# A change to a kernel

A Trainium2 kernel in raw Bass. Each change is traced through the code before it is run; then its result is given, and at the end why.

## The inputs

From the reference program:

~~~python
kernel_name = 'mk_dlrm_tower_d1_rec_r8_f8fbd5'
~~~

The reference program's inputs, by name, type and shape:

~~~text
r_dense_x: float32 [512, 128]
ids: int32 [512, 26]
tbl_0: float32 [1000, 128]
tbl_1: float32 [1250, 128]
tbl_2: float32 [12500, 128]
tbl_3: float32 [125000, 128]
tbl_4: float32 [1250, 128]
tbl_5: float32 [1000, 128]
tbl_6: float32 [1250, 128]
tbl_7: float32 [1250, 128]
tbl_8: float32 [1000, 128]
tbl_9: float32 [12500, 128]
tbl_10: float32 [1250, 128]
tbl_11: float32 [12500, 128]
tbl_12: float32 [1000, 128]
tbl_13: float32 [12500, 128]
tbl_14: float32 [12500, 128]
tbl_15: float32 [1000, 128]
tbl_16: float32 [12500, 128]
tbl_17: float32 [12500, 128]
tbl_18: float32 [12500, 128]
tbl_19: float32 [1000, 128]
tbl_20: float32 [1250, 128]
tbl_21: float32 [1000, 128]
tbl_22: float32 [1250, 128]
tbl_23: float32 [1250, 128]
tbl_24: float32 [1000, 128]
tbl_25: float32 [1250, 128]
W_top1: float32 [479, 512]
b_top1: float32 [512]
W_top2: float32 [512, 256]
b_top2: float32 [256]
W_top3: float32 [256, 1]
~~~

## The kernel

This version passes the check below.

~~~python
from contextlib import ExitStack
from functools import partial
import concourse.bass as bass
from concourse import mybir
F32 = mybir.dt.float32
F32R = mybir.dt.float32r
I32 = mybir.dt.int32
ALU = mybir.AluOpType
ACT = mybir.ActivationFunctionType
P = 128
B, D = 512, 128
FIELDS = 26
VECS = FIELDS + 1
QUAD = 32
TILES = B // P
PICKED = [0, 5, 8, 12, 15, 19, 21, 24]
SMALL = 1000
ROWS_EACH = 8
PADDED = P * ROWS_EACH
HALF = ROWS_EACH // 2
QUARTERS = 4
K = len(PICKED)
BY_ACT = 2
BY_DVE = ROWS_EACH - BY_ACT
TURNS, ROWS_ONCE = 2, BY_DVE // 2
PACE_FROM, PACE = 2, 2
GATHERED = [f for f in range(FIELDS) if f not in PICKED]
AHEAD = K + 1
FRONT = 5
ORDER = [FIELDS] + PICKED[:FRONT - 1] + GATHERED[:2] + PICKED[FRONT - 1:] + GATHERED[2:]
PAIR = (FRONT, FRONT + 1)
DUPS = FRONT
SLOTS = DUPS + VECS
COLS = VECS - 1
GROUP = P // QUAD
HALVES = 2
COUPLES = P // 4
WIDE = 64
STEPS, EARLY = 5, 3
LATE = STEPS - EARLY
EARLY_COLS = VECS - GROUP * STEPS
LATE_COLS = EARLY_COLS + GROUP * EARLY
LOW_COLS = EARLY_COLS - 1
LOWS = [(3, 1), (2, 1 + EARLY)]
PAIR_ROW, PAIR_STEP = P - 1, STEPS - 1
def height(q, early):
    return DUPS + (EARLY_COLS + EARLY * (q + 1) - 1 if early else LATE_COLS + LATE * (q + 1) - 1)
SPARES = ([(q, height(q, True), QUAD - height(q, True), range(0, EARLY)) for q in range(GROUP)]
          + [(q, height(q, False), QUAD - height(q, False), range(EARLY, STEPS if q < GROUP - 1 else PAIR_STEP))
             for q in range(GROUP)])
def first_feature(n):
    at = 0
    for _, _, rows_each, js in SPARES[:n]:
        at = at + rows_each * len(js) if at < P else 0
    return min(at, P - SPARES[n][2] * len(SPARES[n][3]))
BLOCKS = [[5, 6], [11, 12, 13, 14], [15, 16, 17, 18], [19, 20, 21, 22], [23, 24, 25, 26]]
NB = len(BLOCKS)
TP = 2
FIRST = [("lookup", 0), ("block", 0, 0), ("lookup", 1), ("block", 0, 1), ("lookup", 2), ("block", 0, 2),
         ("lookup", 3), ("block", 0, 3), ("lookup", 4), ("block", 0, 4), ("lookup", 5), ("block", 1, 0),
         ("lookup", 6), ("block", 1, 1), ("lookup", 7), ("block", 1, 2)]
BY_ACT_BLOCKS = [(0, k) for k in range(NB)] + [(1, 0), (1, 1)]
LAST = TILES - 1
EARLY_BLOCKS = 3
def row_of(v):
    return v - FRONT if v in PAIR else v - AHEAD
WARM, WARM_IDS, WARM_ROWS = 5, 3, 4
WARM_SECOND, WARM_THIRD = 16, 6
N1, N2 = 512, 256
C1 = N1 // P
def build(nc, x_t, x_p, ids, picked_ids, picked_tables, tables, w1, b1, w2, b2, w3, out):
    ids_v = ids.rearrange("(p t) f -> p t f", t=TILES)
    with ExitStack() as ctx:
        def sb(name, shape, dt=F32):
            return ctx.enter_context(nc.sbuf_tensor(name, shape, dt))
        def pb(name, shape):
            return ctx.enter_context(nc.psum_tensor(name, shape, F32))
        def sem(name):
            return ctx.enter_context(nc.semaphore(name))
        row_no = sb("row_no", [P, ROWS_EACH])
        neg_row = sb("neg_row", [P, ROWS_EACH])
        ids_i = sb("ids_i", [K, B], I32)
        ids_r = sb("ids_r", [K, B], F32R)
        pick = sb("pick", [K, K, P], F32R)
        off = sb("off", [P, 2, B])
        tbl = sb("tbl", [P, K, ROWS_EACH, D])
        hot = sb("hot", [P, 2, ROWS_EACH, B], F32R)
        part = sb("part", [P, 2, 2, ROWS_EACH, D], F32R)
        ident = sb("ident", [P, P])
        idx = sb("idx", [P, TILES, FIELDS], I32)
        rows = sb("rows", [P, 2, VECS - AHEAD, D])
        found = sb("found", [D, AHEAD, B])
        xt = sb("xt", [D, 2, P, SLOTS])
        both = sb("both", [P, D])
        dot = sb("dot", [P, TILES])
        zt = sb("zt", [P, STEPS, TILES, P])
        w1_sb = sb("w1_sb", [P, STEPS, N1])
        w2_sb = sb("w2_sb", [P, C1, N2])
        w3_sb = sb("w3_sb", [P, N2])
        b1_sb = sb("b1_sb", [P, C1])
        b2_sb = sb("b2_sb", [P, N2])
        ones = sb("ones", [1, P])
        h1 = sb("h1", [P, C1, P])
        h2 = sb("h2", [P, N2])
        sums = sb("sums", [P, N2])
        y_sb = sb("y_sb", [P, TILES])
        tp = pb("tp", [P, TP, 4, P])
        gram = pb("gram", [P, COUPLES, WIDE])
        hid = pb("hid", [P, 2, 4, P])
        def ids_bank(i):
            n = COUPLES // 4
            return gram[:, n * i:n * (i + 1), :].rearrange("p g v -> p (g v)")
        def dve_ids(k):
            return ids_bank(k % 4)
        def act_ids(k):
            return ids_bank(k % 4 if k else 3)
        def ps2(t):
            place_of = hid[:, t % 2, 2:4, :] if t < LAST else tp[:, 0, 0:2, :]
            return place_of.rearrange("p a b -> p (a b)")
        def lookup_bank(k):
            return hid[:, k % 2, :, :].rearrange("d a b -> d (a b)")
        def chunk(t, c):
            return tp[:, 1, 0, :] if (t, c) == (LAST, 2) else hid[:, (t + c) % 2, c // 2, :]
        s_no = sem("row_no_ready")
        s_zero = sem("ident_zeroed")
        s_ident = sem("ident_ready")
        s_ones = sem("ones_ready")
        s_pick = sem("pick_ready")
        s_picked = sem("picked_ids_in")
        s_ids = sem("picked_ids_converted")
        s_spread = sem("ids_spread")
        s_first = sem("first_ids_spread_for_act")
        s_dot = sem("pair_product_ready")
        s_pair = [sem(f"pair_product_in_z_{t}") for t in range(TILES)]
        s_spare = sem("dense_rows_in")
        s_tbl = [sem(f"picked_table_in_{k}") for k in range(K)]
        s_hot = sem("one_hot_ready")
        s_off = sem("distance_ready")
        s_last = sem("last_one_hots_ready")
        s_hi = sem("high_part_ready")
        s_lo = sem("low_part_ready")
        s_look = sem("looked_up")
        s_found = sem("found_copied")
        s_idx = sem("idx_in")
        s_dense = sem("dense_in")
        s_xp = sem("looked_up_in_xt")
        s_rows = [[sem(f"rows_in_{i}_{k}") for k in range(NB)] for i in range(2)]
        s_end = [sem(f"last_row_in_{i}") for i in range(2)]
        s_w1 = sem("w1_in")
        s_w2 = sem("w2_in")
        s_small = sem("w3_and_biases_in")
        s_pool = sem("pool_passed")
        s_pace = sem("gather_begins")
        s_warm = sem("warmed_up")
        s_tr = [sem(f"transposed_in_bank_{i}") for i in range(TP)]
        s_xt = [sem(f"bank_{i}_in_xt") for i in range(TP)]
        s_gram = sem("gram_ready")
        s_main_a = sem("main_rows_copied_act")
        s_main_v = sem("main_rows_copied_dve")
        s_za = sem("z_copied_act")
        s_zv = sem("z_copied_dve")
        s_l1 = sem("layer1_ready")
        s_h1 = sem("h1_ready")
        s_l2 = sem("layer2_ready")
        s_sum = sem("bias_added")
        s_y = sem("y_ready")
        s_out = sem("out_written")
        block = ctx.enter_context(nc.Block())
        gathers = [16 * (len(blk) - (k == NB - 1)) for k, blk in enumerate(BLOCKS)]
        def place(t, k):
            n = NB * t + k
            return n % TP, n // TP + 1
        def xt_block(eng, copy, t, k):
            blk = BLOCKS[k]
            i, n = place(t, k)
            eng.wait_ge(s_tr[i], n)
            copy(xt[:, t % 2, :, DUPS + blk[0]:DUPS + blk[-1] + 1],
                 tp[:, i, 0:len(blk), :].rearrange("d f b -> d b f")).then_inc(s_xt[i], 1)
        def ahead(eng, copy, t, last):
            here = found[:, :, P * t:P * (t + 1)]
            copy(xt[:, t % 2, :, 0:2 * FRONT].rearrange("d b (o k) -> d b o k", o=2),
                 here[:, 0:FRONT, :].rearrange("d (o k) b -> d b o k", o=1).to_broadcast([D, P, 2, FRONT]))
            after = DUPS + FRONT + len(PAIR)
            return copy(xt[:, t % 2, :, after:after + last + 1 - FRONT],
                        here[:, FRONT:last + 1, :].rearrange("d k b -> d b k"))
        def mine(s, n, v0, v1):
            v = COLS * (s % 2)
            return gram[QUAD * s:QUAD * s + n, :, v + v0:v + v1].rearrange("p g v -> p v g")
        def z_early(copy, t, samples):
            for q in range(GROUP):
                n, v = height(q, True), EARLY_COLS - 1 + EARLY * q
                for s in samples:
                    last = copy(zt[QUAD * q:QUAD * q + n, 0:EARLY, t, QUAD * s:QUAD * (s + 1)],
                                mine(s, n, v, v + EARLY))
            return last
        def z_late(copy, t, samples):
            for q in range(GROUP):
                n, v = height(q, False), LATE_COLS - 1 + LATE * q
                for s in samples:
                    last = copy(zt[QUAD * q:QUAD * q + n, EARLY:STEPS, t, QUAD * s:QUAD * (s + 1)],
                                mine(s, n, v, v + LATE))
            return last
        def z_lows(copy, t, samples):
            for q, v in LOWS:
                for s in samples:
                    last = copy(zt[QUAD * q:QUAD * q + DUPS, 0:EARLY, t, QUAD * s:QUAD * (s + 1)],
                                mine(s, DUPS, v - 1, v - 1 + EARLY))
            return last
        def z_copies(eng, copy, t, samples, main_done, done, between=(), then=()):
            eng.wait_ge(s_gram, t + 1)
            z_early(copy, t, samples).then_inc(main_done, 1)
            for step in between:
                step()
            if t < LAST:
                z_late(copy, t, samples)
            for step in then:
                step()
            eng.wait_ge(main_done, t + 1)
            z_lows(copy, t, samples).then_inc(done, 1)
        def z_rest(eng, copy, samples, done):
            eng.wait_ge(s_gram, TILES + 1)
            z_late(copy, LAST, samples).then_inc(done, 1)
        @block.sync
        def _(sp):
            def table_load(k):
                sp.dma_start(tbl[:, k], picked_tables[k].rearrange("(p c) d -> p c d", c=ROWS_EACH)
                             ).then_inc(s_tbl[k], 16)
            sp.dma_start(idx[:, :, :], ids_v).then_inc(s_idx, 16)
            for k in range(3):
                table_load(k)
            sp.dma_start(found[:, 0, :], x_p).then_inc(s_dense, 16)
            for k in range(3, K):
                table_load(k)
            for to, small in ((w3_sb, w3.to_broadcast([P, N2])), (b1_sb, b1), (b2_sb, b2.to_broadcast([P, N2]))):
                sp.dma_start(to[:, :], small).then_inc(s_small, 16)
            for i, (q, r, rows_each, js) in enumerate(SPARES):
                n, m = first_feature(i), rows_each * len(js)
                sp.dma_start(zt[QUAD * q + r:QUAD * q + r + rows_each, js[0]:js[-1] + 1, :, :].rearrange("i j t b -> i j (t b)"),
                             x_t[n:n + m].rearrange("(i j) b -> i j b", j=len(js))).then_inc(s_spare, 16)
            for j in range(STEPS):
                sp.dma_start(w1_sb[:, j, :], w1[:, j, :]).then_inc(s_w1, 16)
            sp.dma_start(w2_sb[:, :, :], w2.rearrange("(c p) n -> p c n", p=P)).then_inc(s_w2, 16)
            for t in range(TILES):
                sp.wait_ge(s_dot, t + 1)
                for h in range(HALVES):
                    for a in range(2):
                        n, at = WIDE * h + QUAD * a, WIDE * h + a
                        sp.dma_start(zt[PAIR_ROW:PAIR_ROW + 1, PAIR_STEP, t, n:n + QUAD],
                                     dot[at:at + 2 * QUAD - 1:2, t:t + 1]).then_inc(s_pair[t], 16)
            sp.wait_ge(s_y, TILES)
            sp.dma_start(out.rearrange("(p t) o -> p (t o)", t=TILES), y_sb[:, :]).then_inc(s_out, 16)
            sp.wait_ge(s_out, 16)
        @block.gpsimd
        def _(pool):
            pool.memset(ident[:, :], 0.0).then_inc(s_zero, 1)
            pool.wait_ge(s_zero, 1)
            pool.affine_select(out=ident[:, :], in_=ident[:, :], compare_op=ALU.not_equal, fill=1.0,
                               base=0, pattern=[[-1, P]], channel_multiplier=1).then_inc(s_ident, 1)
            pool.iota(row_no[:, :], [[1, ROWS_EACH]], base=0, channel_multiplier=ROWS_EACH,
                      allow_small_or_imprecise_dtypes=True).then_inc(s_no, 1)
            pool.iota(neg_row[:, :], [[-1, ROWS_EACH]], base=0, channel_multiplier=-ROWS_EACH,
                      allow_small_or_imprecise_dtypes=True).then_inc(s_no, 1)
            pool.wait_ge(s_idx, 16)
            for t in range(TILES):
                for k, blk in enumerate(BLOCKS):
                    if t >= 2:
                        i, n = place(t - 2, k)
                        pool.wait_ge(s_tr[i], n)
                        if k == 0:
                            pool.wait_ge(s_dot, t - 1)
                        pool.sem_inc(s_pool, 1)
                    for p in blk:
                        f = ORDER[p]
                        n = (VECS - AHEAD) * t + row_of(p) - PACE_FROM
                        if n % PACE == 0 and n // PACE < TURNS * K:
                            pool.sem_inc(s_pace, 1)
                        pool.indirect_dma_start(
                            rows[:, t % 2, row_of(p), :], None, tables[f][:, :],
                            bass.IndirectOffsetOnAxis(ap=idx[:, t, f:f + 1], axis=0),
                        ).then_inc(s_end[t % 2] if p == VECS - 1 else s_rows[t % 2][k], 16)
        @block.scalar
        def _(act):
            def copy(dst, src):
                return act.activation(dst, src, ACT.Copy)
            def high_part(k, halves=(0, 1)):
                act.wait_ge(s_tbl[k], 16)
                if k >= 2:
                    act.wait_ge(s_look, k - 1)
                for n in halves:
                    half = slice(HALF * n, HALF * (n + 1))
                    copy(part[:, k % 2, 0, half], tbl[:, k, half]).then_inc(s_hi, 1)
            def squares(k):
                if k:
                    act.wait_ge(s_spread, k + 1)
                    act.wait_ge(s_last, k)
                else:
                    act.wait_ge(s_first, 1)
                for n, c in enumerate(range(BY_DVE, ROWS_EACH)):
                    act.activation(off[:, n, :], act_ids(k), ACT.Square, bias=neg_row[:, c:c + 1]).then_inc(s_off, 1)
            def last_one_hots(k):
                if k >= 2:
                    act.wait_ge(s_look, k - 1)
                for n, c in enumerate(range(BY_DVE, ROWS_EACH)):
                    act.wait_ge(s_off, BY_ACT * k + n + 1)
                    made = act.activation(hot[:, k % 2, c, :], off[:, n, :], ACT.Relu, bias=1.0, scale=-1.0)
                made.then_inc(s_last, 1)
            act.dma_start(ids_i[:, :], picked_ids).then_inc(s_picked, 16)
            act.wait_ge(s_picked, 16)
            copy(ids_r[:, :], ids_i[:, :]).then_inc(s_ids, 1)
            act.wait_ge(s_no, 2)
            high_part(0, (0,))
            squares(0)
            high_part(0, (1,))
            last_one_hots(0)
            squares(1)
            high_part(1)
            last_one_hots(1)
            squares(2)
            for step in FIRST:
                if step[0] == "block":
                    if step[1:] in BY_ACT_BLOCKS:
                        xt_block(act, copy, *step[1:])
                    continue
                k = step[1]
                act.wait_ge(s_look, k + 1)
                if k == K - 1:
                    copy(xt[:, 0, :, DUPS + len(PAIR) + K], lookup_bank(k)[:, 0:P]).then_inc(s_xp, 1)
                copy(found[:, k + 1, :], lookup_bank(k)).then_inc(s_found, 1)
                if k + 2 < K:
                    high_part(k + 2)
                    last_one_hots(k + 2)
                if k + 3 < K:
                    squares(k + 3)
                if k == K - 2:
                    act.wait_ge(s_dense, 16)
                    act.wait_ge(s_found, K - 1)
                    ahead(act, copy, 0, K - 1)
            act.wait_ge(s_small, 48)
            def relus(t, chunks):
                for c in chunks:
                    act.wait_ge(s_l1, C1 * t + (c + 1))
                    act.activation(h1[:, c, :], chunk(t, c), ACT.Relu, bias=b1_sb[:, c:c + 1]).then_inc(s_h1, 1)
            act.wait_ge(s_found, K)
            ahead(act, copy, 1, K).then_inc(s_xp, 1)
            z_copies(act, copy, 0, (0, 1), s_main_a, s_za, [partial(xt_block, act, copy, 1, 4)])
            ahead(act, copy, 2, K).then_inc(s_xp, 1)
            z_copies(act, copy, 1, (0, 1), s_main_a, s_za, [partial(relus, 0, (0, 1)), partial(xt_block, act, copy, 2, 1)],
                     [partial(relus, 0, (2, 3))])
            relus(1, range(C1))
            ahead(act, copy, 3, K).then_inc(s_xp, 1)
            z_copies(act, copy, 2, (0, 1), s_main_a, s_za)
            xt_block(act, copy, 3, 1)
            relus(2, (0, 1))
            z_copies(act, copy, LAST, (0, 1), s_main_a, s_za, [partial(relus, 2, (2, 3)), partial(xt_block, act, copy, LAST, 3)])
            xt_block(act, copy, LAST, 4)
            z_rest(act, copy, (0, 1), s_za)
            relus(LAST, range(C1))
        @block.vector
        def _(dve):
            dve.wait_ge(s_ident, 1)
            dve.tensor_copy(pick[:, :, :], ident[0:K, 0:K].rearrange("a (b o) -> a b o", o=1).to_broadcast([K, K, P])
                            ).then_inc(s_pick, 1)
            dve.memset(ones[:, :], 1.0).then_inc(s_ones, 1)
            dve.wait_ge(s_no, 2)
            def low_quarter(k, n):
                here = slice(n * ROWS_EACH // QUARTERS, (n + 1) * ROWS_EACH // QUARTERS)
                dve.wait_ge(s_hi, 2 * k + 1 + n // 2)
                dve.tensor_tensor(part[:, k % 2, 1, here], tbl[:, k, here], part[:, k % 2, 0, here],
                                  ALU.subtract).then_inc(s_lo, 1)
            def table(k):
                dve.wait_ge(s_spread, k + 1)
                if k:
                    dve.wait_ge(s_off, BY_ACT * (k + 1))
                if k >= 2:
                    dve.wait_ge(s_look, k - 1)
                for n in range(TURNS):
                    c = ROWS_ONCE * n
                    dve.wait_ge(s_pace, TURNS * k + n + 1)
                    dve.tensor_tensor(hot[:, k % 2, c:c + ROWS_ONCE, :],
                                      dve_ids(k).rearrange("p (o n) -> p o n", o=1).to_broadcast([P, ROWS_ONCE, B]),
                                      row_no[:, c:c + ROWS_ONCE].rearrange("p (c o) -> p c o", o=1).to_broadcast([P, ROWS_ONCE, B]),
                                      ALU.is_equal).then_inc(s_hot, 1)
                    low_quarter(k, 2 * n)
                    low_quarter(k, 2 * n + 1)
            def pair_product(t):
                dve.wait_ge(s_rows[t % 2][0], gathers[0] * (t // 2 + 1))
                if t:
                    dve.wait_ge(s_dot, t)
                dve.scalar_tensor_tensor(both[:, :], rows[:, t % 2, 0, :], 1.0, rows[:, t % 2, 1, :], ALU.mult, ALU.mult,
                                         accum_out=dot[:, t:t + 1]).then_inc(s_dot, 1)
            table(0)
            table(1)
            pair_product(0)
            for k in range(2, K):
                table(k)
            dve.wait_ge(s_small, 48)
            def results(t):
                dve.wait_ge(s_l2, t + 1)
                summed = ps2(t)
                if t < LAST:
                    dve.tensor_tensor(sums[:, :], ps2(t), b2_sb[:, :], ALU.add).then_inc(s_sum, 1)
                    dve.wait_ge(s_sum, t + 1)
                    summed = sums[:, :]
                dve.scalar_tensor_tensor(h2[:, :], summed, 0.0, w3_sb[:, :], ALU.max, ALU.mult,
                                         accum_out=y_sb[:, t:t + 1]).then_inc(s_y, 1)
            xt_block(dve, dve.tensor_copy, 1, 2)
            xt_block(dve, dve.tensor_copy, 1, 3)
            z_copies(dve, dve.tensor_copy, 0, (2, 3), s_main_v, s_zv)
            xt_block(dve, dve.tensor_copy, 2, 0)
            pair_product(1)
            pair_product(2)
            z_copies(dve, dve.tensor_copy, 1, (2, 3), s_main_v, s_zv)
            xt_block(dve, dve.tensor_copy, 2, 2)
            results(0)
            xt_block(dve, dve.tensor_copy, 2, 3)
            xt_block(dve, dve.tensor_copy, 2, 4)
            z_copies(dve, dve.tensor_copy, 2, (2, 3), s_main_v, s_zv)
            results(1)
            xt_block(dve, dve.tensor_copy, 3, 0)
            pair_product(3)
            xt_block(dve, dve.tensor_copy, 3, 2)
            z_copies(dve, dve.tensor_copy, LAST, (2, 3), s_main_v, s_zv)
            results(2)
            z_rest(dve, dve.tensor_copy, (2, 3), s_zv)
            results(LAST)
        @block.tensor
        def _(pe):
            def spread(k):
                if k >= 4:
                    pe.wait_ge(s_hot, TURNS * (k - 3))
                if k == 3:
                    pe.wait_ge(s_off, BY_ACT)
                pe.matmul(dve_ids(k), pick[:, k, :], ids_r[:, :], start=True, stop=True).then_inc(s_spread, 1)
            def lookup(k):
                i = k % 2
                if k >= 2:
                    pe.wait_ge(s_found, k - 1)
                for n in range(2):
                    for c in range(ROWS_EACH):
                        if n == 0 and c in (0, HALF):
                            pe.wait_ge(s_hi, 2 * k + 1 + c // HALF)
                        if (k, n, c) == (0, 0, ROWS_ONCE):
                            stay_warm(1, WARM_ROWS)
                        if n == 0 and c < BY_DVE and c % ROWS_ONCE == 0:
                            pe.wait_ge(s_hot, TURNS * k + 1 + c // ROWS_ONCE)
                        if n == 0 and c == BY_DVE:
                            pe.wait_ge(s_last, k + 1)
                        if n == 1 and c % (ROWS_EACH // QUARTERS) == 0:
                            pe.wait_ge(s_lo, QUARTERS * k + 1 + c * QUARTERS // ROWS_EACH)
                        last = pe.matmul(lookup_bank(k), part[:, i, n, c, :], hot[:, i, c, :],
                                         start=n == 0 and c == 0, stop=n == 1 and c == ROWS_EACH - 1)
                last.then_inc(s_look, 1)
            def transposes(t, k):
                i, n = place(t, k)
                pe.wait_ge(s_rows[t % 2][k], gathers[k] * (t // 2 + 1))
                if n > 1:
                    pe.wait_ge(s_xt[i], n - 1)
                for at, p in enumerate(BLOCKS[k]):
                    if p == VECS - 1:
                        pe.wait_ge(s_end[t % 2], 16 * (t // 2 + 1))
                    last = pe.transpose(tp[:, i, at, :], rows[:, t % 2, row_of(p), :], ident[:, :])
                last.then_inc(s_tr[i], 1)
            def blocks_in_xt(t, blocks):
                for k in blocks:
                    i, n = place(t, k)
                    pe.wait_ge(s_xt[i], n)
            def z_done(n):
                pe.wait_ge(s_za, n)
                pe.wait_ge(s_zv, n)
            def products(t, couples, v0, v1):
                for g in couples:
                    for h in range(HALVES):
                        b = 2 * (COUPLES * h + g)
                        last = pe.matmul(
                            gram[WIDE * h:WIDE * (h + 1), g, 0:2 * COLS].rearrange("p (a v) -> p a v", a=2)[:, :, v0 - 1:v1 - 1],
                            xt[:, t % 2, b:b + 2, :].rearrange("d a v -> d (a v)"), xt[:, t % 2, b:b + 2, DUPS + v0:DUPS + v1],
                            start=True, stop=True, tile_position=(0, WIDE * h))
                return last
            def layer1(t, c, steps):
                for j in steps:
                    last = pe.matmul(chunk(t, c), w1_sb[:, j, P * c:P * (c + 1)], zt[:, j, t, :],
                                     start=j == 0 and (t < LAST or c < 3), stop=j == STEPS - 1, skip_group_check=True)
                if steps[-1] == STEPS - 1:
                    last.then_inc(s_l1, 1)
            def bias2(t):
                pe.matmul(ps2(t), ones[0:1, :], b2_sb[0:1, :], start=True, stop=False, skip_group_check=True)
            def layer2(t, j):
                pe.wait_ge(s_h1, C1 * t + j + 1)
                last = pe.matmul(ps2(t), h1[:, j, :], w2_sb[:, j, :], start=j == 0 and t < LAST, stop=j == C1 - 1, skip_group_check=True)
                if j == C1 - 1:
                    last.then_inc(s_l2, 1)
            def stay_warm(bank, times):
                for _ in range(times):
                    pe.matmul(hid[:, bank, 2, :], ident[:, :], ident[:, :], start=True, stop=True, skip_group_check=True)
            pe.wait_ge(s_ident, 1)
            for n in range(WARM):
                last = pe.matmul(hid[:, 0, n % 4, :], ident[:, :], ident[:, :], start=True, stop=True)
            last.then_inc(s_warm, 1)
            pe.wait_ge(s_warm, 1)
            pe.wait_ge(s_pick, 1)
            pe.wait_ge(s_ids, 1)
            spread(0)
            pe.matmul(act_ids(0), pick[:, 0, :], ids_r[:, :], start=True, stop=True).then_inc(s_first, 1)
            spread(1)
            spread(2)
            stay_warm(1, WARM_IDS)
            for step in FIRST:
                if step[0] == "block":
                    transposes(*step[1:])
                    continue
                k = step[1]
                lookup(k)
                if k + 3 < K:
                    spread(k + 3)
            def ready_for_products(t, blocks):
                blocks_in_xt(t, blocks)
                pe.wait_ge(s_xp, t + 1)
            def ready_for_layer1(t):
                z_done(t + 1)
                pe.wait_ge(s_pair[t], 64)
            def chunks(t, some):
                for c in some:
                    if c == 1 and t:
                        pe.wait_ge(s_y, t)
                    if c >= 2:
                        pe.wait_ge(s_h1, C1 * t + c - 1)
                    layer1(t, c, range(STEPS))
            def layer2_all(t):
                pe.wait_ge(s_h1, C1 * t + 3)
                for j in range(C1):
                    layer2(t, j)
            whole = (1, VECS)
            half = COUPLES // 2
            ready_for_products(0, range(NB))
            pe.wait_ge(s_hot, TURNS * K)
            products(0, range(0, half), *whole)
            transposes(1, 3)
            products(0, range(half, COUPLES), *whole).then_inc(s_gram, 1)
            transposes(1, 4)
            pe.wait_ge(s_found, K - 1)
            stay_warm(0, WARM_SECOND)
            transposes(2, 0)
            z_done(1)
            ready_for_products(1, range(NB))
            products(1, range(COUPLES), *whole).then_inc(s_gram, 1)
            transposes(2, 1)
            pe.wait_ge(s_found, K)
            pe.wait_ge(s_ones, 1)
            pe.wait_ge(s_spare, 16 * len(SPARES))
            pe.wait_ge(s_w1, 16 * STEPS)
            pe.wait_ge(s_w2, 16)
            pe.wait_ge(s_small, 48)
            ready_for_layer1(0)
            chunks(0, range(C1))
            transposes(2, 2)
            layer2_all(0)
            transposes(2, 3)
            ready_for_layer1(1)
            chunks(1, (0, 1, 2))
            transposes(2, 4)
            chunks(1, (3,))
            ready_for_products(2, range(NB))
            products(2, range(COUPLES), *whole).then_inc(s_gram, 1)
            transposes(3, 0)
            layer2_all(1)
            transposes(3, 1)
            stay_warm(0, WARM_THIRD)
            ready_for_layer1(2)
            chunks(2, (0,))
            transposes(3, 2)
            chunks(2, (1,))
            ready_for_products(LAST, range(EARLY_BLOCKS))
            products(LAST, range(COUPLES), 1, LATE_COLS).then_inc(s_gram, 1)
            chunks(2, (2, 3))
            transposes(LAST, 3)
            layer2_all(2)
            ready_for_layer1(LAST)
            layer1(LAST, 0, range(EARLY))
            transposes(LAST, 4)
            blocks_in_xt(LAST, (3,))
            bias2(LAST)
            blocks_in_xt(LAST, (4,))
            products(LAST, range(COUPLES), *whole).then_inc(s_gram, 1)
            pe.wait_ge(s_y, LAST)
            for c in range(1, C1):
                layer1(LAST, c, range(EARLY))
            z_done(TILES + 1)
            for c in range(C1):
                if c == C1 - 1:
                    pe.wait_ge(s_h1, C1 * LAST + 2)
                layer1(LAST, c, range(EARLY, STEPS))
            for j in range(C1):
                layer2(LAST, j)
def weight_rows():
    row = {}
    for i in range(VECS):
        for j in range(i + 1, VECS):
            row[i, j] = len(row)
    pairs = len(row)
    out = [[pairs + D] * STEPS for _ in range(P)]
    def pair(a, b):
        return row[min(ORDER[a], ORDER[b]), max(ORDER[a], ORDER[b])]
    for q in range(GROUP):
        for j in range(STEPS):
            v = EARLY_COLS + EARLY * q + j if j < EARLY else LATE_COLS + LATE * q + j - EARLY
            for r in range(v):
                out[QUAD * q + DUPS + r][j] = pair(r, v)
    for q, first in LOWS:
        for j in range(EARLY):
            for r in range(min(first + j, DUPS) if first + j <= LOW_COLS else 0):
                out[QUAD * q + r][j] = pair(r, first + j)
    out[PAIR_ROW][PAIR_STEP] = pair(*PAIR)
    placed = 0
    for i, (q, r0, rows_each, js) in enumerate(SPARES):
        n = first_feature(i)
        for r in range(r0, r0 + rows_each):
            for j in js:
                if n == placed:
                    out[QUAD * q + r][j] = pairs + n
                    placed += 1
                n += 1
    assert placed == D
    return out
def kernel(**inputs):
    import numpy as np
    import concourse.bacc as bacc
    from concourse.bass_utils import run_bass_kernel_spmd as run
    nc = bacc.Bacc("TRN2", target_bir_lowering=False, num_devices=1)
    arrays = {}
    def give(name, a):
        arrays[name] = np.ascontiguousarray(a)
        return nc.dram_tensor(name, a.shape, mybir.dt.from_np(arrays[name].dtype), kind="ExternalInput").ap()
    w1 = np.asarray(inputs["W_top1"])
    padded = np.concatenate([w1, np.zeros((1, N1), w1.dtype)])
    couples = np.arange(P).reshape(2, 2, QUAD).transpose(0, 2, 1).reshape(P)
    x = np.asarray(inputs["r_dense_x"]).reshape(P, TILES, D)
    ids = np.asarray(inputs["ids"]).reshape(P, TILES, FIELDS)[couples]
    args = [
        give("x_t", x.transpose(2, 1, 0).reshape(D, B)),
        give("x_p", x[couples].transpose(2, 1, 0).reshape(D, B)),
        give("ids", ids.reshape(B, FIELDS)),
        give("picked_ids", ids[:, :, PICKED].transpose(2, 1, 0).reshape(K, B)),
        give("picked_tables", np.stack([np.pad(np.asarray(inputs[f"tbl_{f}"]), ((0, PADDED - SMALL), (0, 0))) for f in PICKED])),
        {f: give(f"tbl_{f}", inputs[f"tbl_{f}"]) for f in GATHERED},
        give("w1", padded[np.array(weight_rows())]),
        give("b1", np.asarray(inputs["b_top1"]).reshape(C1, P).T),
        give("w2", inputs["W_top2"]),
        give("b2", np.asarray(inputs["b_top2"]).reshape(1, N2)),
        give("w3", np.asarray(inputs["W_top3"]).reshape(1, N2)),
    ]
    out = nc.dram_tensor("y", (B, 1), F32, kind="ExternalOutput").ap()
    build(nc, *args, out)
    return run(nc, [arrays], core_ids=[0]).results[0]["y"]
~~~

## The check

Each version is built for the chip and then run in the instruction-level simulator with its race detector on. The run must end, and the outputs must be finite and agree with the reference within bounds. A version can fail by a data race, a semaphore race, a deadlock, NaN or inf, wrong values, a read of memory that it has not written, or a refusal by the build. The simulator fills memory that was never written with NaN and refuses most reads of bytes that still belong to an earlier tile. The race detector takes semaphore waits and drains, with what follows from them, as order. Queue order serves between TensorE's matmuls and transposes, except in the row-tile case below; on another engine it does not order a compute instruction's write after an earlier compute instruction's read, whatever the distance. It also counts as data races, when nothing orders them, two engines on one PSUM bank and 32-partition quadrant, reads included; two matmuls from different row tiles of one tiling mode into one bank and quadrant; and two Pool instructions in which different Q7 cores both read or both write the same 16 partitions, the cores being counted from each operand's start partition. A wait on an engine's compute instruction covers its earlier compute instructions. Most reads of SBUF or PSUM bytes last written under another tensor's name are refused, padding included.

## Change 1, to the kernel above

~~~diff
--- before.py
+++ after.py
@@ -22,8 +22,8 @@
 K = len(PICKED)
 BY_ACT = 2
 BY_DVE = ROWS_EACH - BY_ACT
+MORE_BY_ACT = 2
 TURNS, ROWS_ONCE = 2, BY_DVE // 2
-PACE_FROM, PACE = 2, 2
 GATHERED = [f for f in range(FIELDS) if f not in PICKED]
 AHEAD = K + 1
 FRONT = 5
@@ -65,7 +65,7 @@
 def row_of(v):
     return v - FRONT if v in PAIR else v - AHEAD
 WARM, WARM_IDS, WARM_ROWS = 5, 3, 4
-WARM_SECOND, WARM_THIRD = 16, 6
+WARM_SECOND = 16
 N1, N2 = 512, 256
 C1 = N1 // P
 def build(nc, x_t, x_p, ids, picked_ids, picked_tables, tables, w1, b1, w2, b2, w3, out):
@@ -150,7 +150,6 @@
         s_w2 = sem("w2_in")
         s_small = sem("w3_and_biases_in")
         s_pool = sem("pool_passed")
-        s_pace = sem("gather_begins")
         s_warm = sem("warmed_up")
         s_tr = [sem(f"transposed_in_bank_{i}") for i in range(TP)]
         s_xt = [sem(f"bank_{i}_in_xt") for i in range(TP)]
@@ -271,9 +270,6 @@
                         pool.sem_inc(s_pool, 1)
                     for p in blk:
                         f = ORDER[p]
-                        n = (VECS - AHEAD) * t + row_of(p) - PACE_FROM
-                        if n % PACE == 0 and n // PACE < TURNS * K:
-                            pool.sem_inc(s_pace, 1)
                         pool.indirect_dma_start(
                             rows[:, t % 2, row_of(p), :], None, tables[f][:, :],
                             bass.IndirectOffsetOnAxis(ap=idx[:, t, f:f + 1], axis=0),
@@ -304,6 +300,14 @@
                     act.wait_ge(s_off, BY_ACT * k + n + 1)
                     made = act.activation(hot[:, k % 2, c, :], off[:, n, :], ACT.Relu, bias=1.0, scale=-1.0)
                 made.then_inc(s_last, 1)
+            def more_one_hots(k):
+                act.wait_ge(s_last, k + 1)
+                for n, c in enumerate(range(BY_DVE - MORE_BY_ACT, BY_DVE)):
+                    act.activation(off[:, n, :], act_ids(k), ACT.Square, bias=neg_row[:, c:c + 1]).then_inc(s_off, 1)
+                for n, c in enumerate(range(BY_DVE - MORE_BY_ACT, BY_DVE)):
+                    act.wait_ge(s_off, BY_ACT * (k + 1) + n + 1)
+                    made = act.activation(hot[:, k % 2, c, :], off[:, n, :], ACT.Relu, bias=1.0, scale=-1.0)
+                made.then_inc(s_last, 1)
             act.dma_start(ids_i[:, :], picked_ids).then_inc(s_picked, 16)
             act.wait_ge(s_picked, 16)
             copy(ids_r[:, :], ids_i[:, :]).then_inc(s_ids, 1)
@@ -322,6 +326,8 @@
                         xt_block(act, copy, *step[1:])
                     continue
                 k = step[1]
+                if k == K - 2:
+                    more_one_hots(K - 1)
                 act.wait_ge(s_look, k + 1)
                 if k == K - 1:
                     copy(xt[:, 0, :, DUPS + len(PAIR) + K], lookup_bank(k)[:, 0:P]).then_inc(s_xp, 1)
@@ -346,9 +352,9 @@
             ahead(act, copy, 2, K).then_inc(s_xp, 1)
             z_copies(act, copy, 1, (0, 1), s_main_a, s_za, [partial(relus, 0, (0, 1)), partial(xt_block, act, copy, 2, 1)],
                      [partial(relus, 0, (2, 3))])
-            relus(1, range(C1))
+            relus(1, (0, 1))
             ahead(act, copy, 3, K).then_inc(s_xp, 1)
-            z_copies(act, copy, 2, (0, 1), s_main_a, s_za)
+            z_copies(act, copy, 2, (0, 1), s_main_a, s_za, [partial(relus, 1, (2, 3))])
             xt_block(act, copy, 3, 1)
             relus(2, (0, 1))
             z_copies(act, copy, LAST, (0, 1), s_main_a, s_za, [partial(relus, 2, (2, 3)), partial(xt_block, act, copy, LAST, 3)])
@@ -375,10 +381,10 @@
                     dve.wait_ge(s_look, k - 1)
                 for n in range(TURNS):
                     c = ROWS_ONCE * n
-                    dve.wait_ge(s_pace, TURNS * k + n + 1)
-                    dve.tensor_tensor(hot[:, k % 2, c:c + ROWS_ONCE, :],
-                                      dve_ids(k).rearrange("p (o n) -> p o n", o=1).to_broadcast([P, ROWS_ONCE, B]),
-                                      row_no[:, c:c + ROWS_ONCE].rearrange("p (c o) -> p c o", o=1).to_broadcast([P, ROWS_ONCE, B]),
+                    count = ROWS_ONCE - MORE_BY_ACT if (k, n) == (K - 1, TURNS - 1) else ROWS_ONCE
+                    dve.tensor_tensor(hot[:, k % 2, c:c + count, :],
+                                      dve_ids(k).rearrange("p (o n) -> p o n", o=1).to_broadcast([P, count, B]),
+                                      row_no[:, c:c + count].rearrange("p (c o) -> p c o", o=1).to_broadcast([P, count, B]),
                                       ALU.is_equal).then_inc(s_hot, 1)
                     low_quarter(k, 2 * n)
                     low_quarter(k, 2 * n + 1)
@@ -388,11 +394,9 @@
                     dve.wait_ge(s_dot, t)
                 dve.scalar_tensor_tensor(both[:, :], rows[:, t % 2, 0, :], 1.0, rows[:, t % 2, 1, :], ALU.mult, ALU.mult,
                                          accum_out=dot[:, t:t + 1]).then_inc(s_dot, 1)
-            table(0)
-            table(1)
+            for k in range(K):
+                table(k)
             pair_product(0)
-            for k in range(2, K):
-                table(k)
             dve.wait_ge(s_small, 48)
             def results(t):
                 dve.wait_ge(s_l2, t + 1)
@@ -443,6 +447,8 @@
                             stay_warm(1, WARM_ROWS)
                         if n == 0 and c < BY_DVE and c % ROWS_ONCE == 0:
                             pe.wait_ge(s_hot, TURNS * k + 1 + c // ROWS_ONCE)
+                        if n == 0 and k == K - 1 and c == BY_DVE - MORE_BY_ACT:
+                            pe.wait_ge(s_last, K + 1)
                         if n == 0 and c == BY_DVE:
                             pe.wait_ge(s_last, k + 1)
                         if n == 1 and c % (ROWS_EACH // QUARTERS) == 0:
@@ -556,15 +562,15 @@
             layer2_all(0)
             transposes(2, 3)
             ready_for_layer1(1)
-            chunks(1, (0, 1, 2))
+            chunks(1, (0,))
             transposes(2, 4)
-            chunks(1, (3,))
+            chunks(1, (1,))
             ready_for_products(2, range(NB))
             products(2, range(COUPLES), *whole).then_inc(s_gram, 1)
+            chunks(1, (2, 3))
             transposes(3, 0)
             layer2_all(1)
             transposes(3, 1)
-            stay_warm(0, WARM_THIRD)
             ready_for_layer1(2)
             chunks(2, (0,))
             transposes(3, 2)
~~~

### Trace

1. The diff in order.
   - Constants: `MORE_BY_ACT = 2` is added; `PACE_FROM`, `PACE` and `WARM_THIRD` go.
   - `s_pace` is deleted, with its Pool increments and the DVE wait.
   - ACT gains `more_one_hots(k)`: it reads `act_ids(k)`, writes `off`, writes rows 4 and 5 of `hot[:, k % 2]`, and increments `s_off` by 2 and `s_last` by 1. It is called with k = 7 before the `s_look` wait of step 6.
   - ACT `relus(1, ...)` is split; chunks 2 and 3 move between the early and late copies of `z_copies(2)`.
   - DVE `table` uses `count` instead of `ROWS_ONCE`; it is 1 for (k, n) = (7, 1).
   - DVE `pair_product(0)` moves behind all eight tables.
   - PE `lookup(7)` gains `pe.wait_ge(s_last, K + 1)` at c = 4.
   - PE: chunks of sample tile 1 are reordered around `transposes(2, 4)` and `products(2)`; `stay_warm(0, WARM_THIRD)` goes.

2. The pace. The Pool increments preceded gathers and the DVE waited on them before one-hots. The tables read `dve_ids(k)`, `row_no`, `tbl` and `part`, none of which a gather writes. Their own waits stay: `s_spread`, `s_off`, `s_look`, `s_hi`. The removed pair carried pacing only, and no `s_pace` use remains.

3. Row coverage for k = 7. DVE turn 0 writes rows 0 to 2. Turn 1 has c = 3 and count = 3 − 2 = 1, so it writes row 3. ACT `more_one_hots` covers `range(4, 6)`, rows 4 and 5. `last_one_hots(7)` covers 6 and 7. All eight rows are written once. The values agree: `Relu(1 - (id - row)^2)` is 1 on a match and 0 for other integers.

4. Counts. `squares(0..7)` brings `s_off` to 16, so the new pair gives 17 and 18, and the waits are `BY_ACT * 8 + n + 1` = 17, 18. `s_last` is 8 after `last_one_hots(7)` and 9 after the new function. PE waits for 9 at c = 4, before it reads rows 4 and 5. The later wait for 8 at c = 6 is already met. No other wait on `s_off` exceeds 16.

5. Is `off` overwritten while still being read? `last_one_hots(7)` reads `off[:, 0]` and `off[:, 1]`, and its last Relu increments `s_last` to 8. `act.wait_ge(s_last, k + 1)` waits for 8 and covers both reads. The write of `hot[:, 1, 4:6]` must follow `lookup(5)`; ACT waited for `s_look` ≥ 6 in `last_one_hots(7)`. Both close.

6. Which PSUM bank does the new Square read? `ids_bank(i)` is 8 groups of 64 fp32, 512 values, exactly one 2 KiB bank of `gram`. `act_ids(7)` is `ids_bank(7 % 4)` = bank 3. `dve_ids(7)` is also `ids_bank(3)`. All 128 partitions are read on both sides, so every quadrant coincides.

7. What kept ACT and DVE apart on such a bank for ordinary tables? `squares(k)` on ACT increments `s_off` to 2(k + 1), and `table(k)` starts with `dve.wait_ge(s_off, BY_ACT * (k + 1))`. For k = 3 that is 8, so both ACT reads are over before the DVE reads bank 3. For k = 0 ACT has bank 3 and DVE bank 0. For k = 7 the threshold is 16, met by `squares(7)` in step 4 of `FIRST`. The new reads are increments 17 and 18, behind that threshold.

8. Does something else order the new Squares after the DVE reads of `table(7)`? ACT's waits before them: `s_look` ≥ 6; `s_tbl[7]`; `s_off` ≥ 16; `s_tr` for block (1, 0); `s_last` ≥ 8. `s_look` = 6 means `lookup(5)`, which needed `s_hot` ≥ 12 and `s_lo` ≥ 24, hence table 5 only. `transposes(1, 0)` is issued after `lookup(5)` and before `lookup(6)`, so it carries nothing from table 7. The wait for `s_look` ≥ 7 comes after `more_one_hots(7)`, and even `lookup(6)` asks only for `s_hot` ≥ 14.

9. The opposite direction: does `table(7)` come after the new Squares? Its first `tensor_tensor` waits for `s_spread` 8, `s_off` 16 and `s_look` 6. Then `low_quarter(7, 0)` and `(7, 1)` wait for `s_hi` ≥ 15, the first half of `high_part(7)`, issued before the new code. The second `tensor_tensor`, also reading bank 3, adds nothing from ACT later than that. So two DVE reads and two ACT reads of bank 3 are unordered. The Trainium skill's page "PSUM — Partial Sum Buffer" says a ScalarE read with a VectorE read on one bank and quadrant raises a collision, and colliding readers mostly get wrong data. Both being reads does not excuse it.

10. PE against the new reads. `products(0)` later writes bank 3 of `gram`, after `s_xp` ≥ 1, which ACT increments in step 7, behind its waits for `s_off` 17 and 18. That is ordered. `spread(7)` precedes through `s_spread` ≥ 8 in `squares(7)`.

11. Could the moved `pair_product(0)` stall anything? Pool's t = 2 gathers wait for `s_dot` ≥ 1. The lookups and the blocks in `FIRST` need only t = 0 and t = 1 gathers. No cycle forms.

12. Tile 1 chunks. `chunk(1, 0)` and `chunk(1, 2)` lie in `hid` bank 1, `chunk(1, 1)` and `chunk(1, 3)` in bank 0. Chunk 1 waits for `s_y` ≥ 1, chunk 2 for `s_h1` ≥ 5, chunk 3 for 6. ACT provides 5 and 6 through `relus(1, (0, 1))` before `z_copies(2)`. `products(2)` needs `s_xp` 3, already given, and DVE blocks (2, 2), (2, 3) and (2, 4), which wait only on transposes issued earlier. After `s_gram` = 3, ACT's `relus(1, (2, 3))` waits for `s_l1` 7 and 8, issued right behind. `layer2_all(1)` waits for `s_h1` ≥ 7, so bank 1 is free of ACT. `chunk(2, 0)` in bank 0 follows `layer2(1, 3)` with `s_h1` ≥ 8. No deadlock or collision here.

13. Weighing: counts, row coverage, `off` reuse and the chunk reordering all close. The bank 3 reads of step 9 are unordered on every schedule, because no wait links them either way. The forecast is a data race through a PSUM bank conflict between ACT's extra Squares and DVE's `table(7)`.

Verdict before the run: it fails with a data race (chance of passing: 4 in 100).

### Result

The version failed with a data race.

~~~text
PsumBankConflict: PSUM bank conflict (core 0): Activation READ(gram) and the earlier DVE READ(gram) both use PSUM bank 5, partitions 0-31, and nothing orders them: the earlier instruction is DVE instruction #48 and engine Activation is only synchronized with DVE instructions through #38.
Prior Instruction I-739 : DVE TensorTensor out=[dt.float32r@hot_set+5632:[[8192, 128], [1, 512]]] in=[dt.float32@gram_set+1536:[[2048, 128], [1, 512]], dt.float32@row_no_set+3:[[8, 128], [1, 1], [0, 512]]] op=AluOpType.is_equal  update:S[one_hot_ready]++1
Current Instruction I-481 : ACT Activation wait:S[last_one_hots_ready]>=8 out=[dt.float32@off_set:[[1024, 128], [1, 512]]] in=[dt.float32@gram_set+1536:[[2048, 128], [1, 512]], dt.float32@neg_row_set+4:[[8, 128], [1, 1]], 1, 0] func=ActivationFunctionType.Square  update:S[distance_ready]++1
~~~

## Trying a fix

Step 9 found it: `gram_set+1536` in PSUM bank 5 is `ids_bank(3)`; I-739 is `table(7)`'s second one-hot (`hot_set+5632`, row 3), I-481 the first extra Square (`neg_row_set+4`). ACT needs a wait on `s_hot` 16 before it, covering both DVE reads.

~~~diff
--- before.py
+++ after.py
@@ -303,4 +303,5 @@
             def more_one_hots(k):
                 act.wait_ge(s_last, k + 1)
+                act.wait_ge(s_hot, TURNS * (k + 1))
                 for n, c in enumerate(range(BY_DVE - MORE_BY_ACT, BY_DVE)):
                     act.activation(off[:, n, :], act_ids(k), ACT.Square, bias=neg_row[:, c:c + 1]).then_inc(s_off, 1)
~~~

The sixteenth `s_hot` increment belongs to the last DVE read of that bank, so both extra Squares follow it. The new risk is a deadlock, but `table(7)` needs only `s_spread` 8, `s_off` 16, `s_look` 6 and `s_hi` up to 15 before that increment, all supplied without the new Squares. The other counts and the moved tile 1 chunks close in the trace, so a hidden second fault seems unlikely. Chance of passing: 93 in 100.

The patched version passed the check.

The pass confirms that `s_hot` ≥ 16 orders the extra Squares after both comparisons of `table(7)`, without a deadlock; the patched version was not run on a chip. The patch cures the fault and keeps the row split, giving up the overlap with those comparisons. The forecast's "the last DVE read of that bank" is false: `z_copies(0)` reads it later, after `products(0)`, which `s_xp` holds behind the Squares.

## Why change 1 failed

The deciding rule, reads included, is in the stated check and in the Trainium skill's page "PSUM — Partial Sum Buffer". Before the change, every ACT Square for k = 7 was counted in the `s_off` threshold of 16 that `table(7)` waits for. By that page a collision is to be expected on a chip whenever two such reads overlap; this kernel was not run on one.

The trace in hindsight. The forecast was right, by the true cause, and steps 6 to 9 decide it. The DVE issues two instructions before the tables and six per table, so table 5 ends at #38 and the second comparison of `table(7)` is #48, as the message has them. Step 9 finds two DVE and two ACT reads unordered; the message names one pair. The first run stopped there and did not test steps 10 to 12. The patched version passed with the later `pair_product(0)` and the reordered chunks unchanged, which settles those doubts for the simulator.

To carry over. When an engine's accesses to a PSUM bank and quadrant that another engine also reads or writes are moved or extended, recount the semaphore thresholds that separated the two engines. Unless the moved or added accesses go to another bank or quadrant, waits and drains, existing or new, with what follows from them, must order them, because even two reads of one bank and quadrant by different engines collide when they overlap.
